# A change to a kernel

A Trainium2 kernel in raw Bass. Each change is traced through the code before it is run; then its result is given, and at the end why.

## The inputs

From the reference program:

~~~python
kernel_name = 'mk_adaln_attn_ffn_d2_seqx_r8_2f8465'
~~~

The reference program's inputs, by name, type and shape:

~~~text
x: float32 [16, 128, 128]
itok_B_0_7: int32 [16]
fside_Bx2_0: float32 [16, 2]
condB_angle: float32 [16]
condB_zX: float32 [16]
condB_zY: float32 [16]
condB_zR: float32 [16]
itok_B_0_2: int32 [16]
L0_cond_weight: float32 [8, 128, 128]
L0_cond_bias: float32 [8, 128]
L0_attn_W_key: float32 [16, 128, 64]
L0_attn_W_query: float32 [16, 128, 64]
L0_attn_W_values: float32 [16, 128, 64]
L0_attn_W_output: float32 [16, 64, 128]
L0_attn_Bias_key: float32 [16, 64]
L0_attn_Bias_query: float32 [16, 64]
L0_attn_Bias_values: float32 [16, 64]
L0_attn_Bias_output: float32 [128]
L0_ffn_Wqkv: float32 [6, 128, 3072]
L0_ffn_q_scale: float32 [6, 64]
L0_ffn_k_scale: float32 [6, 64]
L0_ffn_Wo: float32 [6, 1024, 128]
L0_ffn_ln_g: float32 [6, 128]
L0_ffn_ln_b: float32 [6, 128]
L0_ffn_W1: float32 [6, 128, 682]
L0_ffn_b1: float32 [6, 682]
L0_ffn_W2: float32 [6, 341, 128]
L0_ffn_b2: float32 [6, 128]
L1_attn_Wq: float32 [128, 128]
L1_attn_Wk: float32 [128, 128]
L1_attn_Wv: float32 [128, 256]
L1_attn_Wg: float32 [128, 256]
L1_attn_Wgk1: float32 [128, 16]
L1_attn_Wgk2: float32 [16, 128]
L1_attn_bgk2: float32 [128]
L1_attn_Wo: float32 [256, 128]
L1_attn_rms_w: float32 [64]
L1_cond2_expert_wi: float32 [4, 128, 512]
L1_cond2_expert_wo: float32 [4, 512, 128]
L1_cond2_share_wi: float32 [3, 128, 512]
L1_cond2_share_wo: float32 [3, 512, 128]
L1_cond2_gate_vecs: float32 [3, 4]
L1_cond2_gate_w1: float32 [512, 128]
L1_cond2_gate_w2: float32 [128, 4]
L1_ffn_Wg: float32 [128, 8]
L1_ffn_bg: float32 [8]
L1_ffn_W1: float32 [8, 128, 128]
L1_ffn_b1: float32 [8, 128]
L1_ffn_W2: float32 [8, 128, 128]
L1_ffn_b2: float32 [8, 128]
~~~

## The kernel

This version passes the check below. Parts that the changes do not touch are left out, as marked.

~~~python
from contextlib import ExitStack
import numpy as np
import concourse.bass as bass
from concourse import mybir
F32 = mybir.dt.float32
BF16 = mybir.dt.bfloat16
I32 = mybir.dt.int32
ALU = mybir.AluOpType
ACT = mybir.ActivationFunctionType
AX = mybir.AxisListType
B = 16
P = 128
N = B * P
HALF = P // 2
CH = 4
CW = CH * P
NCH = B // CH
HEADS, HD = 16, 64
GROUPS = 4
GH = HEADS // GROUPS
GV = GH * HD
TICKS = B * GROUPS
DEPTH = 6
LOCAL = DEPTH * TICKS
WINDOW = 32
INNER = int(P * 4 * 2 / 3)
FCH = [(0, P), (P, P), (2 * P, INNER - 2 * P)]
SUBJ = 8
MASKED = -1e30
LOWEST = -3e38
L2_EPS = 1e-12 ** 2
LN_EPS = 1e-5
FILL = 1e-10
SIDE, WIN = 16, 32
TILES = P // SIDE
QUADS = P // WIN
RG_STEPS = TILES // 2
RG_GROUPS = 2 * TILES
RG_LATE = 5
LINE = P + WIN
RG_SIZE = 2600 * LINE
FAR = P + SIDE
GRID = (P - 1) / P
SLOPES = 4
FIRST_GATHER = 11
CENTRE = (P - 1) / 2
ROUND = 1.5 * 2.0 ** 23
TWO_PI = (6.28125, 0.0019350051879882812, 3.0199159795074593e-07)
PI_BELOW = 3.1415925
GLH, GLK, GLV, RANK = 4, 32, 64, 16
GATE_NORM = 16.0
TYPES, F, FJ, NEXP = 3, 512, 4, 7
PAIRS, JOBS, MJOBS = B // 2, 5 * B, NCH * 8
ME = 8
M_FIRST = 62
GLA_AHEAD, GLA_LENGTH = 4, 25
C_SCORE, C_V, C_EXP, C_TURN, C_ATTEND, C_OUT, C_ADD = 1, 2, 2, 3, 4, 5, 6
C_BIAS, C_SUBJECT = 3, 2
C_SLOTS = TICKS + C_ADD
L_QKV, L_ROPE, L_COS, L_SUM, L_TURN, L_SCORE, L_V, L_MOVE, L_EXP, L_PROB, L_PROJ = 1, 2, 3, 4, 5, 6, 5, 6, 7, 8, 9
FFN_FIRST, FFN_EVERY = TICKS // NCH + L_PROJ, TICKS // NCH
F_SHIFT, F_MEAN, F_SQUARE, F_VAR, F_SPREAD, F_GATE, F_GELU, F_UP, F_DOWN = 0, 1, 2, 3, 6, 7, 10, 11, 14
TAIL, SLOTS = LOCAL + L_PROJ, LOCAL + L_PROJ + FFN_EVERY + 2
TYPED = FFN_FIRST + F_GELU + 1 + 4 * FFN_EVERY
LOAD_UP, LOAD_DOWN = 17, 20
LATER = {0: (1, 2), 1: (2, 1), 8: (10, 0), 9: (10, 1)}
SLOT_V = ((0, 1), (0, 0), (1, 1))
BAND = 2 * WINDOW
GB = GH * BAND
SPANS = ((0, 0, BAND), (WINDOW, BAND, BAND + WINDOW), (BAND, BAND + WINDOW, P))
BLOCKS = ((0, 0), (0, WINDOW), (WINDOW, 2 * WINDOW), (2 * WINDOW, 3 * WINDOW))
R_CB, R_LNG, R_LNB, R_B2, R_MB1, R_GK, R_BO = 0, 8, 14, 20, 26, 34, 35
R_B1 = 36
R_QK = R_B1 + 6 * DEPTH
R_BV = R_QK + 4 * GROUPS
ROWS = R_BV + HEADS * HD // P
RG_PHASE = 4 + len(TWO_PI)
RG_CONST = 2 + TILES + SIDE + B + 1 + 3 * SIDE
# ... lines 79 to 197 left out
class AttentionSemaphores:
    def __init__(self, sem):
# ... lines 200 to 219 left out
        self.v_spread = sem("attn_v_spread")
        self.o_ready = sem("attn_o_ready")
        self.p_scaled = sem("attn_p_scaled")
        self.oT_moved = sem("attn_oT_moved")
# ... lines 224 to 227 left out
def build(nc, d, out):
    with ExitStack() as ctx:
        def sb(name, shape, dt=F32):
            return ctx.enter_context(nc.sbuf_tensor(name, shape, dt))
        def sem(name):
            return ctx.enter_context(nc.semaphore(name))
        bank = [ctx.enter_context(nc.psum_tensor(f"bank{i}", [P, 512], F32)) for i in range(6)]
        scores = ctx.enter_context(nc.psum_tensor("scores", [P, 2, 512], F32))
# ... lines 236 to 244 left out
        XT = sb("XT", [P, N])
        ZT = sb("ZT", [P, N])
# ... lines 247 to 314 left out
        rg_images = nc.dram_tensor("rg_images", (RG_SIZE,), F32, kind="Internal").ap()
# ... lines 316 to 374 left out
        def up_of(e):
            return e_up_w[:, e * F:(e + 1) * F] if e < 4 else share_up[:, (e - 4) * F:(e - 3) * F]
        def down_of(e):
            return e_down_w[:, e * F:(e + 1) * F].rearrange("p (j e) -> p j e", j=FJ) if e < 4 \
                else share_down[:, e - 4, :, :]
# ... lines 380 to 382 left out
        def heads(ap):
            return ap.rearrange("p (h e) -> p h e", e=HD)
        def over(ap, shape, axis):
            return ap.unsqueeze(axis).to_broadcast(shape)
        def live(t):
            return 0 <= t < LOCAL
        @block.sync
        def _(sp):
# ... lines 391 to 436 left out
            def load_attention(src_qkv):
                for i in range(2):
                    sp.dma_start(wqk[:, :, i, :], src_qkv[:, i * HEADS * HD:(i + 1) * HEADS * HD]
                                 .rearrange("e (g n) -> e g n", g=GROUPS)).then_inc(s.wqkv_loaded, 16)
                sp.dma_start(wv[:, :], src_qkv[:, 2 * HEADS * HD:3 * HEADS * HD]).then_inc(s.wqkv_loaded, 16)
            def load_wo(src):
                sp.dma_start(wo[:, :, :], src.rearrange("(c p) e -> p c e", p=P)).then_inc(s.wo_loaded, 16)
            def load_up(up):
                sp.dma_start(w1[:, :], up).then_inc(s.wffn_loaded, 16)
            def load_down(dn):
                sp.dma_start(w2[:, 0:2, :], dn[0:2 * P, :].rearrange("(j p) e -> p j e", p=P))\
                    .then_inc(s.wffn_loaded, 16)
                sp.dma_start(w2[0:FCH[2][1], 2, :], dn[2 * P:INNER, :]).then_inc(s.wffn_loaded, 16)
# ... lines 450 to 488 left out
            for t in range(LOCAL + 32):
                if live(t):
                    near, far = vt[t % 3], vx[t % 2]
                    sp.wait_ge(a.v_moved, TICKS + t + 1)
                    sp.wait_ge(a.o_ready, TICKS + t - 1)
                    if t:
                        sp.wait_ge(a.v_spread, 64 * t)
# ... lines 496 to 535 left out
        def causal(t):
            return 0 <= t < TICKS
        def projected(u, delay):
            t = u - delay
            return t // GROUPS if causal(t) and t % GROUPS == GROUPS - 1 else None
        def subject_of(u):
            b, rest = divmod(u + C_SUBJECT, GROUPS)
            return b if rest == 0 and 0 < b < B else None
        def pe_causal(pe):
            def subject_product(b):
                pe.wait_ge(s.wsel_ready, b + 1)
                if b == 2:
                    pe.wait_ge(a.vbias_added, 1)
                if b >= 3:
                    pe.wait_ge(a.added, b - 2)
                pe.matmul(cond_ps, wsel[:, b % 2, 0:P], XT[:, b * P:(b + 1) * P], start=True, stop=True)\
                    .then_inc(s.cond_ready, 1)
            def queries(t):
                b, g = divmod(t, GROUPS)
                if g == 0:
                    pe.wait_ge(s.ys_ready, b + 1)
                if t >= 2:
                    pe.wait_ge(a.qkT_moved, t - 1)
                for c in range(4):
                    mm = pe.matmul(qk_ps[t % 2][:, c * P:(c + 1) * P], wqk[:, g, c // 2, c % 2 * P:(c % 2 + 1) * P],
                                   ys[b % 2], start=True, stop=True)
                mm.then_inc(a.qk_ready, 1)
            def turn_probs(t):
                pe.wait_ge(a.p_scaled, t + 1)
                if t:
                    pe.wait_ge(a.pT_moved, t)
                for h in range(GH):
                    mm = pe.transpose(pT_ps[:, h * P:(h + 1) * P], pr[t % 2][:, h * P:(h + 1) * P], ident[:, :])
                mm.then_inc(a.pT_ready, 1)
            def values(t):
                b, g = divmod(t, GROUPS)
                if t:
                    pe.wait_ge(a.v_moved, t)
                pe.matmul(v_ps, ys[b % 2], wv[:, g * GV:(g + 1) * GV], start=True, stop=True).then_inc(a.v_ready, 1)
# ... lines 575 to 589 left out
            def attend(t):
                pe.wait_ge(a.pT_moved, t + 1)
                pe.wait_ge(a.v_moved, t + 1)
                if t:
                    pe.wait_ge(a.oT_moved, t)
                for h in range(GH):
                    at, row, col = (h % 2 * 2 + h // 2) * P, h % 2 * HD, h // 2 * P
                    mm = pe.matmul(oT_ps[row:row + HD, col:col + P], vt[t % GROUPS][:, h * HD:(h + 1) * HD],
                                   pT[t % 2][:, at:at + P], start=True, stop=True)
                mm.then_inc(a.o_ready, 1)
            def project(b):
                pe.wait_ge(a.oT_moved, GROUPS * (b + 1))
                pe.wait_ge(s.ys_ready, min(b + 3, B))
                for c in range(8):
                    mm = pe.matmul(y_ps, wo[:, c, :], oT[b % 2][:, c * P:(c + 1) * P], start=(c == 0), stop=(c == 7))
                mm.then_inc(a.y_ready, 1)
            def value_bias():
                pe.wait_ge(s.wo_loaded, 16)
                pe.wait_ge(s.ys_ready, 2)
                for c in range(8):
                    mm = pe.matmul(y_ps[:, 0:1], wo[:, c, :], cols[:, R_BV + c:R_BV + c + 1],
                                   start=(c == 0), stop=(c == 7))
                mm.then_inc(a.vbias_summed, 1)
            subject_product(0)
            for u in range(C_SLOTS):
                if causal(u):
                    queries(u)
# ... lines 617 to 620 left out
                if causal(u - C_SCORE):
                    score(u - C_SCORE)
                if causal(u - C_ATTEND):
                    attend(u - C_ATTEND)
                b = projected(u, C_OUT)
                if b is not None:
# ... lines 627 to 632 left out
        def dve_causal(dve):
            def move_queries(t):
                g = t % GROUPS
                dve.wait_ge(a.qk_ready, t + 1)
                if t >= 2:
                    dve.wait_ge(a.sc_ready, t - 1)
                bias = cols[:, R_QK:R_QK + 4 * GROUPS].rearrange("p (i g c) -> p i g c", i=2, g=GROUPS)[:, :, g, :]
                dve.tensor_tensor(qkT[t % 2][:, :].rearrange("p (i c n) -> p i c n", i=2, c=2),
                                  qk_ps[t % 2][:, :].rearrange("p (i c n) -> p i c n", i=2, c=2),
                                  over(bias, [P, 2, 2, P], 3), ALU.add).then_inc(a.qkT_moved, 1)
            def inverse(t):
                dve.wait_ge(a.exp_ready, t + 1)
                if t >= 2:
                    dve.wait_ge(a.p_scaled, t - 1)
                dve.reciprocal(rec[t % 2][:, :], sums[t % 2][:, :]).then_inc(a.rec_ready, 1)
            def maximum(t):
                dve.wait_ge(a.sc_ready, t + 1)
                if t >= 2:
                    dve.wait_ge(a.exp_ready, t - 1)
                filled = t1[t % 2][:, :]
                dve.scalar_tensor_tensor(filled.rearrange("p (r n) -> p r n", r=2), sc_ps, HD ** -0.5,
                                         over(fill[:, :], [P, 2, 2 * P], 1), ALU.mult, ALU.max).then_inc(a.kept, 1)
                dve.wait_ge(a.kept, t + 1)
                dve.tensor_reduce(negmax[t % 2][:, :].rearrange("p (r a) -> p r a", r=2),
                                  filled.rearrange("p (r a k) -> p r a k", r=2, a=2), AX.X, ALU.max,
                                  negate=True).then_inc(a.negmax_ready, 1)
            def add(b):
                dve.wait_ge(a.y_ready, b + 1)
                at = slice(b * P, (b + 1) * P)
                dve.scalar_tensor_tensor(XT[:, at], y_ps, cols[:, R_BO:R_BO + 1], XT[:, at], ALU.add, ALU.add)\
                    .then_inc(a.added, 1)
            for u in range(C_SLOTS + 1):
                b = projected(u, C_ADD)
                if b is not None:
# ... lines 667 to 679 left out
        def act_causal(act):
            def turn_subject(b):
                act.wait_ge(s.cond_ready, b + 1)
                if b >= 2:
                    act.wait_ge(a.v_ready, GROUPS * (b - 1))
                act.activation(ys[b % 2], cond_ps, ACT.Identity, bias=wsel[:, b % 2, P:P + 1]).then_inc(s.ys_ready, 1)
            def outputs(t):
                b, g = divmod(t, GROUPS)
                act.wait_ge(a.o_ready, t + 1)
                if g == 0 and b >= 2:
                    act.wait_ge(a.y_ready, b - 1)
                act.copy(oT[b % 2][:, g * GV:(g + 1) * GV], oT_ps).then_inc(a.oT_moved, 1)
            def probs(t):
                act.wait_ge(a.negmax_ready, t + 1)
                if t >= 2:
                    act.wait_ge(a.pT_ready, t - 1)
                    act.wait_ge(a.rec_ready, t - 1)
                for h in range(GH):
                    ex = act.activation(pr[t % 2][:, h * P:(h + 1) * P], t1[t % 2][:, h * P:(h + 1) * P], ACT.Exp,
                                        bias=negmax[t % 2][:, h:h + 1], scale=1.0,
                                        accum_out=sums[t % 2][:, h:h + 1])
                ex.then_inc(a.exp_ready, 1)
            def move_probs(t):
                act.wait_ge(a.pT_ready, t + 1)
                if t >= 2:
                    act.wait_ge(a.o_ready, t - 1)
                act.copy(pT[t % 2][:, :], pT_ps[:, :]).then_inc(a.pT_moved, 1)
            def move_values(t):
                act.wait_ge(a.v_ready, t + 1)
                if t >= GROUPS:
                    act.wait_ge(a.o_ready, t - GROUPS + 1)
                act.copy(vt[t % GROUPS][:, :], v_ps).then_inc(a.v_moved, 1)
            turn_subject(0)
            for u in range(C_SLOTS):
                if causal(u - C_OUT):
                    outputs(u - C_OUT)
# ... lines 716 to 718 left out
                    move_probs(u - C_TURN)
                if causal(u - C_V):
                    move_values(u - C_V)
                b = subject_of(u)
                if b is not None:
                    turn_subject(b)
        def pool_choose(pool, b):
            if b >= 2:
                pool.wait_ge(s.ys_ready, b - 1)
            who = pool.value_load(subject[0:1, b:b + 1], min_val=0, max_val=SUBJ - 1)
            pool.tensor_copy(wsel[:, b % 2, :], condT[:, bass.ds(who, 1), :]).then_inc(s.wsel_ready, 1)
        def pool_scale(pool, t):
            pool.wait_ge(a.rec_ready, t + 1)
            p = pr[t % 2][:, :].rearrange("p (h k) -> p h k", h=GH)
            pool.tensor_tensor(p, p, over(rec[t % 2][:, :], [P, GH, P], 2), ALU.mult).then_inc(a.p_scaled, 1)
        def rigid_phase(dve):
            dve.wait_ge(s.rg_params, 48)
            small = [0]
            def seq(ins):
                small[0] += 1
                ins.then_inc(s.rg_steps, 1)
                dve.wait_ge(s.rg_steps, small[0])
            seq(dve.tensor_scalar(phase[:, 0, :], angle[:, :], np.pi / 2, None, ALU.add))
            seq(dve.tensor_copy(phase[:, 1, :], angle[:, :]))
            seq(dve.tensor_scalar(turns[:, :, :], phase[:, :, :], 1 / (2 * np.pi), ROUND, ALU.mult, ALU.add))
            seq(dve.tensor_scalar(turns[:, :, :], turns[:, :, :], -ROUND, None, ALU.add))
            for part in TWO_PI:
                seq(dve.scalar_tensor_tensor(phase[:, :, :], turns[:, :, :], -part, phase[:, :, :],
                                             ALU.mult, ALU.add))
            dve.tensor_scalar(phase[:, :, :], phase[:, :, :], PI_BELOW, -PI_BELOW, ALU.min, ALU.max)\
                .then_inc(s.rg_tables, 1)
        def rigid_tables(dve):
            small = [0]
            def seq(ins):
                small[0] += 1
                ins.then_inc(s.rg_steps, 1)
                dve.wait_ge(s.rg_steps, RG_PHASE + small[0])
            seq(dve.tensor_scalar(shift[:, :, :], offset[:, :, :], GRID, CENTRE, ALU.mult, ALU.add))
            dve.wait_ge(s.rg_wave, 1)
            seq(dve.tensor_scalar(step[:, 0:2, :], wave[:, :, :], GRID, None, ALU.mult))
            cos, sin = step[:, 0, :], step[:, 1, :]
            lines = [rg_line[:, i * B * TILES:(i + 1) * B * TILES].rearrange("p (b t) -> p b t", b=B) for i in range(2)]
            ends_ = [rg_line[:, 2 * B * TILES + i * B * 2:2 * B * TILES + (i + 1) * B * 2]
                     .rearrange("p (b h) -> p b h", b=B) for i in range(2)]
            for i, (by_row, by_col) in enumerate(((sin, cos), (cos, sin))):
                seq(dve.tensor_tensor(ends_[i], over(by_row, [P, B, 2], 2), over(rg_row_centre, [P, B, 2], 1), ALU.mult))
                seq(dve.tensor_tensor(lines[i], over(by_col, [P, B, TILES], 2), over(rg_col_centre, [P, B, TILES], 1),
                                      ALU.mult))
                seq(dve.tensor_tensor(lines[i], over(shift[:, :, 1 - i], [P, B, TILES], 2), lines[i],
                                      ALU.add if i == 0 else ALU.subtract))
                seq(dve.tensor_tensor(rg_centre[:, i, :].rearrange("p (b t h) -> p b t h", b=B, t=TILES),
                                      over(lines[i], [P, B, TILES, 2], 3), over(ends_[i], [P, B, TILES, 2], 2), ALU.add))
            seq(dve.tensor_scalar(rg_near[:, :, :], rg_centre[:, :, :], -float(SIDE), float(FAR), ALU.max, ALU.min))
            seq(dve.tensor_scalar(rg_near[:, :, :], rg_near[:, :, :], ROUND, None, ALU.add))
            seq(dve.tensor_scalar(rg_near[:, :, :], rg_near[:, :, :], -ROUND, None, ALU.add))
            for i in range(2):
                seq(dve.scalar_tensor_tensor(rg_from[:, i, :], rg_centre[:, i, :], rg_back, rg_near[:, i, :],
                                             ALU.add, ALU.subtract))
            seq(dve.scalar_tensor_tensor(rg_spot, rg_near[:, 0, :], float(LINE), rg_near[:, 1, :], ALU.mult, ALU.add))
            by_image = rg_spot.rearrange("p (b g) -> p b g", b=B)
            seq(dve.tensor_tensor(by_image, by_image, over(rg_base, [P, B, RG_GROUPS], 2), ALU.add))
            seq(dve.tensor_copy(rg_index, rg_spot))
            for i, by_row in enumerate((sin, cos)):
                seq(dve.tensor_tensor(rg_along[:, i, :].rearrange("p (b j) -> p b j", b=B), over(by_row, [P, B, SIDE], 2),
                                      over(rg_local, [P, B, SIDE], 1), ALU.mult))
            dve.sem_inc(s.rg_tables, 1)
        def pe_images(pe):
            def cut(k):
                b, step = divmod(k, RG_STEPS)
                if step == 0:
                    pe.wait_ge(s.rg_got[b % 3], (b // 3 + 1) * 16 * RG_GROUPS)
                pe.wait_ge(s.rg_xhat, k + 1)
                for u in range(2):
                    n = 2 * k + u
                    if n >= 4:
                        pe.wait_ge(s.rg_prod, n - 3)
                    for half in range(2):
                        g = 2 * (2 * step + u) + half
                        at = (2 * u + half) * SIDE * SIDE
                        for i in range(QUADS):
                            mine = slice(i * WIN, (i + 1) * WIN)
                            mm = pe.matmul(bank[n % 4][mine, half * SIDE * SIDE:(half + 1) * SIDE * SIDE],
                                           rg_win[mine, b, g, :], rg_hx[k % 2][mine, at:at + SIDE * SIDE],
                                           start=True, stop=True)
                    mm.then_inc(s.rg_cut, 1)
            def place(k):
                b, part = divmod(k, RG_STEPS)
                if part == 0:
                    pe.wait_ge(s.rg_prod, 2 * RG_STEPS * (b + 1))
                    if b >= 2:
                        pe.wait_ge(s.rg_moved, b - 1)
                for j in range(part * SIDE // RG_STEPS, (part + 1) * SIDE // RG_STEPS):
                    for half in range(2):
                        for two in range(2):
                            rows_ = slice(two * HALF, (two + 1) * HALF)
                            to = (2 * half + two) * WIN
                            mm = pe.matmul(bank[4 + b % 2][to:to + WIN, 0:P],
                                           rg_place[rows_, SIDE - j:SIDE - j + WIN],
                                           rg_prod_sb[b % 2][rows_, half, j, :, :].rearrange("p t u -> p (t u)"),
                                           start=(j == 0), stop=(j == SIDE - 1), skip_group_check=True)
                if part == RG_STEPS - 1:
                    mm.then_inc(s.rg_placed, 1)
            for k in range(B * RG_STEPS + RG_LATE):
                if k < B * RG_STEPS:
                    cut(k)
                if k >= RG_LATE:
                    place(k - RG_LATE)
        def dve_images(dve):
            def hats(k):
                b, step = divmod(k, RG_STEPS)
                if step == 0:
                    dve.wait_ge(s.rg_slopes, b + 1)
                if k >= 2:
                    dve.wait_ge(s.rg_prod, 2 * (k - 1))
                for m in range(3):
                    col = b * RG_GROUPS + 4 * step + m
                    add = dve.tensor_scalar(rg_hy[k % 2][:, m * SIDE * SIDE:(m + 1) * SIDE * SIDE],
                                            rg_slope[b % SLOPES][:, 1, :], rg_from[:, 1, col:col + 1], None, ALU.add)
                add.then_inc(s.rg_yarg, 1)
                dve.wait_ge(s.rg_yarg, k + 1)
                bits = rg_hy[k % 2][:, 0:3 * SIDE * SIDE].bitcast(I32)
                dve.tensor_scalar(bits, bits, 0x7FFFFFFF, None, ALU.bitwise_and).then_inc(s.rg_yabs, 1)
                dve.wait_ge(s.rg_yabs_last, k + 1)
                dve.wait_ge(s.rg_yabs, k + 1)
                dve.tensor_scalar(rg_hy[k % 2], rg_hy[k % 2], 1.0, -1.0, ALU.min, ALU.add).then_inc(s.rg_yhat, 1)
            def prods(k):
                b, step = divmod(k, RG_STEPS)
                dve.wait_ge(s.rg_yhat, k + 1)
                if step == 0 and b >= 2:
                    dve.wait_ge(s.rg_placed, b - 1)
                for u in range(2):
                    n = 2 * k + u
                    dve.wait_ge(s.rg_cut, n + 1)
                    dve.tensor_tensor(rg_prod_sb[b % 2][:, :, :, 2 * step + u, :],
                                      bank[n % 4][:, :].rearrange("p (h j t) -> p h j t", h=2, j=SIDE),
                                      rg_hy[k % 2][:, u * CW:(u + 1) * CW].rearrange("p (h j t) -> p h j t", h=2, j=SIDE),
                                      ALU.mult).then_inc(s.rg_prod, 1)
            hats(0)
            for k in range(B * RG_STEPS):
                if k + 1 < B * RG_STEPS:
                    hats(k + 1)
                prods(k)
        def act_images(act):
            def hats(k):
                b, step = divmod(k, RG_STEPS)
                if step == 0:
                    act.wait_ge(s.rg_slopes, b + 1)
                if k >= 2:
                    act.wait_ge(s.rg_cut, 2 * (k - 1))
                for m in range(4):
                    col = b * RG_GROUPS + 4 * step + m
                    size = act.activation(rg_hx[k % 2][:, m * SIDE * SIDE:(m + 1) * SIDE * SIDE],
                                          rg_slope[b % SLOPES][:, 0, :], ACT.Abs, bias=rg_from[:, 0, col:col + 1])
                size.then_inc(s.rg_xabs, 1)
                act.wait_ge(s.rg_xabs, k + 1)
                act.activation(rg_hx[k % 2], rg_hx[k % 2], ACT.Relu, bias=1.0, scale=-1.0).then_inc(s.rg_xhat, 1)
                if k >= 2:
                    act.wait_ge(s.rg_prod, 2 * (k - 1))
                act.activation(rg_hy[k % 2][:, 3 * SIDE * SIDE:], rg_slope[b % SLOPES][:, 1, :], ACT.Abs,
                               bias=rg_from[:, 1, col:col + 1]).then_inc(s.rg_yabs_last, 1)
            def move(b):
                act.wait_ge(s.rg_placed, b + 1)
                act.copy(ZT[:, b * P:(b + 1) * P], bank[4 + b % 2][:, 0:P]).then_inc(s.rg_moved, 1)
            for k in range(B * RG_STEPS):
                hats(k)
                if k >= 2 * RG_STEPS + 2 and k % RG_STEPS == 2:
                    move(k // RG_STEPS - 2)
            move(B - 2)
            move(B - 1)
        def pool_slopes(pool, b):
            if b >= SLOPES:
                pool.wait_ge(s.rg_xabs, RG_STEPS * (b - SLOPES + 1))
                pool.wait_ge(s.rg_yarg, RG_STEPS * (b - SLOPES + 1))
                pool.wait_ge(s.rg_yabs_last, RG_STEPS * (b - SLOPES + 1))
            if b == 2:
                pool.wait_ge(a.o_ready, TICKS)
            by_tile = lambda ap: ap.rearrange("p (j t) -> p j t", j=SIDE)
            sin, cos = [rg_along[:, i, b * SIDE:(b + 1) * SIDE] for i in range(2)]
            pool.tensor_tensor(by_tile(rg_slope[b % SLOPES][:, 0, :]), over(sin, [P, SIDE, SIDE], 2), over(cos, [P, SIDE, SIDE], 1),
                               ALU.add)
            pool.tensor_tensor(by_tile(rg_slope[b % SLOPES][:, 1, :]), over(cos, [P, SIDE, SIDE], 2), over(sin, [P, SIDE, SIDE], 1),
                               ALU.subtract).then_inc(s.rg_slopes, 1)
        def pool_gather(pool, n):
            b, g = divmod(n, RG_GROUPS)
            if g == 0:
                pool.wait_ge(s.rg_stored[b % 2], (b // 2 + 1) * 16)
                if b >= 3:
                    pool.wait_ge(s.rg_got[b % 3], b // 3 * 16 * RG_GROUPS)
            pool.indirect_dma_start(rg_win[:, b, g, :], None, rg_images.unsqueeze(1),
                                    bass.IndirectOffsetOnAxis(rg_index[:, n:n + 1], 0)).then_inc(s.rg_got[b % 3], 16)
        def pool_images(pool):
            done = 0
            pool_choose(pool, 0)
            for u in range(C_SLOTS):
                if u % GROUPS == 0 and u // GROUPS + 1 < B:
                    pool_choose(pool, u // GROUPS + 1)
                if causal(u - C_EXP):
                    pool_scale(pool, u - C_EXP)
                if u == FIRST_GATHER:
                    pool.wait_ge(s.rg_tables, 2)
                if u >= FIRST_GATHER:
                    for n in range(2 + (u % GROUPS == 0) + 2 * (u >= TICKS + 2)):
                        pool_gather(pool, done)
                        done += 1
                if TICKS <= u < TICKS + 2:
                    pool_slopes(pool, u - TICKS)
            for b in range(2, SLOPES):
                pool_slopes(pool, b)
            for k in range(B * RG_STEPS):
                b, step = divmod(k, RG_STEPS)
                if k and (done < B * RG_GROUPS or step == 1):
                    pool.wait_ge(s.rg_prod, 2 * k)
                for n in range(min(2, B * RG_GROUPS - done)):
                    pool_gather(pool, done)
                    done += 1
                if step == 1 and SLOPES <= b + SLOPES - 1 < B:
                    pool_slopes(pool, b + SLOPES - 1)
        def ffn_step(u):
            c, step = divmod(u - FFN_FIRST, FFN_EVERY)
            return (c, step) if 0 <= c < DEPTH * NCH else (None, None)
        def ffn_last(u):
            c, step = divmod(u - FFN_FIRST - F_DOWN - 2, FFN_EVERY)
            return c if step == 0 and 0 <= c < DEPTH * NCH else None
        def projections(u, place):
            for t in range(max(u - L_PROJ - 2, 0), u - L_PROJ + 1):
                step = (t + L_PROJ - FFN_FIRST) % FFN_EVERY if t + L_PROJ >= FFN_FIRST else 2
                to, where = LATER.get(step, (step, 2))
                if live(t) and (t + L_PROJ + to - step, where) == (u, place):
                    yield t
        def bursts(u):
            return ffn_step(u)[1] == F_GELU
        def types_dve(dve, part):
            step_no = [0 if part == 0 else 4 + TYPES]
            def ordered(ins):
                step_no[0] += 1
                ins.then_inc(s.e_steps, 1)
                dve.wait_ge(s.e_steps, step_no[0])
            tw = typew[:, :].rearrange("p (t e) -> p t e", t=TYPES)
            if part == 0:
                dve.wait_ge(s.e_loaded, 16 * 9)
                ordered(dve.tensor_reduce(typem[:, :], tw, AX.X, ALU.max))
                ordered(dve.tensor_tensor(tw, tw, over(typem[:, :], [P, TYPES, 4], 2), ALU.subtract))
                ordered(dve.tensor_scalar(typew[:, :], typew[:, :], 10.0, None, ALU.mult))
                dve.sem_inc(s.e_arg, 1)
                ordered(dve.tensor_copy(typef[:, :], typei[:, :]))
                for t in range(TYPES):
                    ordered(dve.tensor_scalar(is_type[:, :, t], typef[:, :], float(t), None, ALU.is_equal))
                return
            dve.wait_ge(s.e_exp, 1)
            ordered(dve.tensor_reduce(typem[:, :], tw, AX.X, ALU.add))
            ordered(dve.reciprocal(typem[:, :], typem[:, :]))
            ordered(dve.tensor_tensor(tw, tw, over(typem[:, :], [P, TYPES, 4], 2), ALU.mult))
            by_type = pick[:, :].rearrange("p (b t) -> p b t", b=B)
            for i in range(2):
                ordered(dve.tensor_tensor(by_type, is_type[:, :, :], over(typew[:, i:i + 11:5], [P, B, TYPES], 1),
                                          ALU.mult))
                dve.tensor_reduce(type_scale[:, :, i], by_type, AX.X, ALU.add).then_inc(s.e_typed, 1)
                dve.wait_ge(s.e_typed, i + 1)
        def pe_local(pe):
            def turn_probs(t, u):
                pe.wait_ge(a.p_scaled, TICKS + t + 1)
                pe.wait_ge(a.pT_moved, TICKS + t)
                pe.wait_ge(a.v_moved, TICKS + min(u - 1 - L_V, LOCAL - 1) + 1)
                for r in range(2):
                    mm = pe.transpose(pTl_ps[:, r * P:(r + 1) * P], pr[t % 2][:, r * P:(r + 1) * P], ident[:, :])
                mm.then_inc(a.pT_ready, 1)
            def queries(t):
                l, b, g = t // TICKS, t // GROUPS, t % GROUPS
                if g == 0:
                    pe.wait_ge(s.xs_ready, 2 * b + 2)
                if l:
                    pe.wait_ge(s.wqkv_loaded, 16 * 12 + 128 * (l - 1) + 16 * (g + 1))
                if t >= 2:
                    pe.wait_ge(a.normed, t - 1)
                pe.matmul(qk_ps[t % 2][:, :], xs[b % 2][:, :], wqk[:, g, :, :].rearrange("p i n -> p (i n)"),
                          start=True, stop=True).then_inc(a.qk_ready, 1)
            def turn_queries(t):
                pe.wait_ge(a.qr_ready, t + 1)
                pe.wait_ge(a.qkT_moved, TICKS + t)
                for c in range(4):
                    mm = pe.transpose(turn_ps[:, c * P:(c + 1) * P], qr[t % 2][:, c * P:(c + 1) * P], ident[:, :])
                mm.then_inc(a.qkT_ready, 1)
            def project(t):
                l, b, g = t // TICKS, t // GROUPS, t % GROUPS
                pe.wait_ge(a.oT_moved, TICKS + t + 1)
                pe.wait_ge(s.wo_loaded, 32 + (64 * (l - 1) + 16 * (g + 1) if l else 0))
                if g == 0:
                    pe.wait_ge(a.added, B + b)
                for c in range(2):
                    mm = pe.matmul(yl_ps, wo[:, 2 * g + c, :], oT[b % 2][:, (2 * g + c) * P:(2 * g + c + 1) * P],
                                   start=(g == 0 and c == 0), stop=(g == GROUPS - 1 and c == 1))
                mm.then_inc(a.y_ready, 1)
            def score(t, u):
                pe.wait_ge(a.qkT_moved, TICKS + t + 1)
                pe.wait_ge(a.exp_ready, TICKS + t)
                if live(u - 1 - L_PROB):
                    pe.wait_ge(a.oT_moved, TICKS + u - L_PROB)
                st = qkT[t % 2]
                for r in range(2):
                    pe.matmul(sl_ps[:, r, :].rearrange("p (a k) -> p a k", a=2), ident16[:, :],
                              over(local_mask[:, :], [P, 2, BAND], 1), start=True, stop=False, skip_group_check=True)
                for pair in range(2):
                    for key, lo in BLOCKS:
                        for r in range(2):
                            row = slice(r * HD, (r + 1) * HD)
                            mm = pe.matmul(sl_ps[lo:lo + WINDOW, r, pair * BAND:(pair + 1) * BAND],
                                           st[row, pair * P + lo:pair * P + lo + WINDOW],
                                           st[row, (2 + pair) * P + key:(2 + pair) * P + key + BAND],
                                           start=False, stop=True, skip_group_check=True)
                mm.then_inc(a.sc_ready, 1)
            def attend(t, u):
                pe.wait_ge(a.pT_moved, TICKS + t + 1)
                pe.wait_ge(a.v_spread, 64 * (t + 1))
                pe.wait_ge(a.oT_moved, TICKS + t)
                if live(u - L_EXP):
                    pe.wait_ge(a.exp_ready, TICKS + u - L_EXP + 1)
                for k, (_, lo, hi) in enumerate(SPANS):
                    for r in range(2):
                        for pair in range(2):
                            row = slice(pair * HD, (pair + 1) * HD)
                            at = SLOT_V[k][pair] * P + r * HD
                            values = vt[t % 3] if k == 2 * pair else vx[t % 2]
                            mm = pe.matmul(ol_ps[r * HD:(r + 1) * HD, pair, lo:hi], values[row, at:at + HD],
                                           pT[t % 2][row, r * P + lo:r * P + hi],
                                           start=True, stop=True, skip_group_check=True)
                mm.then_inc(a.o_ready, 1)
            def values(t):
                l, b, g = t // TICKS, t // GROUPS, t % GROUPS
                pe.wait_ge(a.v_moved, TICKS + t)
                pe.wait_ge(a.pT_moved, TICKS + max(t + L_V - L_PROB + 1, 0))
                if l:
                    pe.wait_ge(s.wqkv_loaded, 16 * 12 + 128 * (l - 1) + 64 + 16 * (g + 1))
                pe.matmul(vl_ps, xs[b % 2][:, :], wv[:, g * GV:(g + 1) * GV], start=True, stop=True)\
                    .then_inc(a.v_ready, 1)
            def ffn(c, step):
                l = c // NCH
                if step == F_MEAN:
                    pe.wait_ge(s.lf_shifted, 2 * (c + 1))
                    if c:
                        pe.wait_ge(s.lf_state, c)
                    pe.matmul(ffn_ps[:, :], mean_w[:, :], xf[c % 2][:, :], start=True, stop=True).then_inc(s.lf_mean, 1)
                if step == F_VAR:
                    pe.wait_ge(s.lf_squared, c + 1)
                    for j in range(CH):
                        mm = pe.matmul(ffn_ps[:, j:j + 1], xq[:, j * P:(j + 1) * P], mean_w[:, 0:1],
                                       start=True, stop=True)
                    mm.then_inc(s.lf_var, 1)
                if step == F_SPREAD:
                    pe.wait_ge(s.lf_rstd, c + 1)
                    for j in range(CH):
                        mm = pe.transpose(ffn_ps[:, j * P:(j + 1) * P], xr[:, j:j + 1].to_broadcast([P, P]), ident[:, :])
                    mm.then_inc(s.lf_spread, 1)
                j = step - F_GATE
                if 0 <= j < 3:
                    o, w = FCH[j]
                    if j == 0:
                        pe.wait_ge(s.wffn_loaded, l * 48 + 16)
                        pe.wait_ge(s.lf_xn, c + 1)
                    else:
                        pe.wait_ge(s.lf_gate, 3 * c + j)
                    pe.matmul(ffn_ps[0:w, :], w1[:, INNER + o:INNER + o + w], xn[:, :], start=True, stop=True)\
                        .then_inc(s.lf_h, 1)
                j = step - F_UP
                if 0 <= j < 3:
                    o, w = FCH[j]
                    if j == 0:
                        pe.wait_ge(s.lf_gate, 3 * c + 3)
                    else:
                        pe.wait_ge(s.lf_gated, 3 * c + j)
                    pe.matmul(ffn_ps[0:w, :], w1[:, o:o + w], xn[:, :], start=True, stop=True).then_inc(s.lf_h, 1)
                if 0 <= step - F_DOWN < 2:
                    down(c, step - F_DOWN)
            def down(c, j):
                l, w = c // NCH, FCH[j][1]
                if j == 0:
                    pe.wait_ge(s.lf_gated, 3 * c + 3)
                    pe.wait_ge(s.wffn_loaded, l * 48 + 48)
                mm = pe.matmul(ffn_ps[:, :], w2[0:w, j, :], hg[j][0:w, :], start=(j == 0), stop=(j == 2))
                if j == 2:
                    mm.then_inc(s.lf_y, 1)
            pe.wait_ge(s.wqkv_loaded, 16 * 12)
            def slot(u):
                if live(u - L_QKV):
                    queries(u - L_QKV)
                if live(u - L_PROB):
                    turn_probs(u - L_PROB, u)
                for t in projections(u, 0):
                    project(t)
                if live(u - L_TURN):
                    turn_queries(u - L_TURN)
                for t in projections(u, 1):
                    project(t)
                c, step = ffn_step(u)
                if c is not None:
                    ffn(c, step)
                c = ffn_last(u)
                if c is not None:
                    down(c, 2)
                if live(u - L_V):
                    values(u - L_V)
                if live(u - L_SCORE):
                    score(u - L_SCORE, u)
# ... lines 1121 to 1127 left out
        def dve_local(dve):
            def tables(l):
                if l >= 2:
                    dve.wait_ge(a.roped_s, (l - 1) * TICKS)
                    dve.wait_ge(a.roped_c, (l - 1) * TICKS)
                if_scale = qkscale[:, l, :, :]
                dve.tensor_tensor(tabc[l % 2][:, :, :], ropec[:, :, :], if_scale, ALU.mult).then_inc(s.tables_ready, 1)
                for f in range(2):
                    mine, other = slice(f * HD // 2, (f + 1) * HD // 2), slice((1 - f) * HD // 2, (2 - f) * HD // 2)
                    dve.tensor_tensor(tabs[l % 2][:, :, mine], ropes[:, :, mine], if_scale[:, :, other], ALU.mult)\
                        .then_inc(s.tables_ready, 1)
# ... lines 1139 to 1177 left out
            def state(c):
                l, at = c // NCH, slice(c % NCH * CW, (c % NCH + 1) * CW)
                dve.wait_ge(s.lf_y, c + 1)
                dve.scalar_tensor_tensor(ZT[:, at], ffn_ps[:, :], cols[:, R_B2 + l:R_B2 + l + 1], ZT[:, at],
                                         ALU.add, ALU.add).then_inc(s.lf_state, 1)
            def add(t):
                if live(t) and t % GROUPS == GROUPS - 1:
                    b = t // GROUPS
                    dve.wait_ge(a.y_ready, B + t + 1)
                    at = slice(b % B * P, (b % B + 1) * P)
                    dve.tensor_tensor(ZT[:, at], yl_ps, ZT[:, at], ALU.add).then_inc(a.added, 1)
            tables(0)
            def turned(t):
                if live(t):
                    dve.wait_ge(a.roped_c, t + 1)
                    dve.wait_ge(a.roped_s, t + 1)
                    if t >= 2:
                        dve.wait_ge(a.qkT_ready, t - 1)
                    dve.tensor_tensor(qr[t % 2][:, :], t1[t % 2][:, :], t2[t % 2][:, :], ALU.add)\
                        .then_inc(a.qr_ready, 1)
# ... lines 1198 to 1208 left out
            def inverse(t):
                if live(t):
                    dve.wait_ge(a.exp_ready, TICKS + t + 1)
                    dve.wait_ge(a.p_scaled, TICKS + t - 1)
                    dve.reciprocal(rec[t % 2][:, :], sums[t % 2][:, :]).then_inc(a.rec_ready, 1)
            def normed(t):
                if live(t):
                    dve.wait_ge(a.rs_ready, t + 1)
                    if t >= 2:
                        dve.wait_ge(a.roped_c, t - 1)
                        dve.wait_ge(a.roped_s, t - 1)
                    dve.tensor_tensor(heads(qn[t % 2][:, :]), heads(qk_ps[t % 2][:, :]),
                                      over(rs[t % 2][:, :], [P, 8, HD], 2), ALU.mult).then_inc(a.normed, 1)
            def summed(t):
                if live(t):
                    dve.wait_ge(a.squared, t + 1)
                    if t >= 2:
                        dve.wait_ge(a.clamped, t - 1)
                    dve.tensor_reduce(ss[t % 2][:, :, 0], heads(sq[t % 2][:, :]), AX.X, ALU.add).then_inc(a.summed, 1)
                    if t >= 2:
                        dve.wait_ge(a.rs_ready, t - 1)
                    dve.wait_ge(a.summed, t + 1)
                    dve.tensor_reduce(ssc[t % 2][:, :], ss[t % 2][:, :, :], AX.X, ALU.max).then_inc(a.clamped, 1)
            def maximum(t, u):
                if live(t):
                    dve.wait_ge(a.sc_ready, TICKS + t + 1)
                    if live(u - L_PROB):
                        dve.wait_ge(a.o_ready, TICKS + u - L_PROB + 1)
                    dve.wait_ge(a.exp_ready, TICKS + t - 1)
                    dve.tensor_reduce(negmax[t % 2][:, :].rearrange("p (r a) -> p r a", r=2),
                                      sl_ps.rearrange("p r (a k) -> p r a k", a=2), AX.X, ALU.max, negate=True)\
                        .then_inc(a.negmax_ready, 1)
            def pT_copy(t):
                if live(t):
                    dve.wait_ge(a.pT_ready, TICKS + t + 1)
                    dve.wait_ge(a.o_ready, TICKS + t - 1)
                    dve.tensor_copy(pT[t % 2][:, 0:GB], pTl_ps).then_inc(a.pT_moved, 1)
            def slot(u):
                t = u - L_PROJ
                if live(t) and bursts(u - 1):
                    b, g = t // GROUPS, t % GROUPS
                    dve.wait_ge(a.o_ready, TICKS + t + 1)
                    if g == 0:
                        dve.wait_ge(a.y_ready, B + max(t - GROUPS, 0))
# ... lines 1253 to 1281 left out
                if live(t) and bursts(u):
                    dve.wait_ge(a.v_ready, TICKS + t + 1)
                    dve.wait_ge(a.o_ready, TICKS + t - 2)
                    dve.wait_ge(a.v_spread, 64 * (t - 2))
                    dve.tensor_copy(vt[t % 3][:, :], vl_ps).then_inc(a.v_moved, 1)
# ... lines 1287 to 1293 left out
        def act_local(act):
            def shift(to, of, edge):
                act.copy(to[0:HALF, :], of[0:HALF, :]).then_inc(edge, 1)
                lag = lambda ap: ap.rearrange("p (b t) -> p b t", t=P)
                act.copy(lag(to[HALF:P, :])[:, :, 1:P], lag(of[HALF:P, :])[:, :, 0:P - 1]).then_inc(edge, 1)
# ... lines 1299 to 1315 left out
            def slot(u):
                t = u - L_MOVE
                if live(t) and not bursts(u - 1):
                    act.wait_ge(a.v_ready, TICKS + t + 1)
                    act.wait_ge(a.o_ready, TICKS + t - 2)
                    act.wait_ge(a.v_spread, 64 * max(t - 2, 0))
                    act.copy(vt[t % 3][:, :], vl_ps).then_inc(a.v_moved, 1)
# ... lines 1323 to 1336 left out
                if live(t) and not bursts(u) and not bursts(u - 1):
                    act.wait_ge(a.pT_ready, TICKS + t + 1)
                    act.wait_ge(a.o_ready, TICKS + t - 1)
                    act.copy(pT[t % 2][:, 0:GB], pTl_ps).then_inc(a.pT_moved, 1)
                t = u - L_PROJ
                if live(t) and not bursts(u - 1):
                    b, g = t // GROUPS, t % GROUPS
                    act.wait_ge(a.o_ready, TICKS + t + 1)
                    if g == 0:
                        act.wait_ge(a.y_ready, B + max(t - GROUPS, 0))
# ... lines 1347 to 1411 left out
        def sections(ap):
            return ap.rearrange("p (b c t) -> p b c t", b=CH, c=2)
        def seqs_of(ap):
            return ap.rearrange("p (b t) -> p b t", b=CH)
        def gla_at(n):
            for c in range(NCH):
                step = n - 20 * (c - 1) + GLA_AHEAD
                if 0 <= step < GLA_LENGTH:
                    yield c, step
        def sequence_at(step, first):
            j, rest = divmod(step - first, 2)
            return j if rest == 0 and 0 <= j < CH else None
        LATE = range(-20 - GLA_AHEAD, JOBS)
        def local_at(n):
            u = TAIL + n - LATE.start
            return u if u < SLOTS else None
# ... lines 1428 to 1494 left out
        def late_ordered(dve, ins):
            late_steps[0] += 1
            ins.then_inc(s.g_steps, 1)
            dve.wait_ge(s.g_steps, late_steps[0])
        def by_head(ap):
            return ap.rearrange("p (h e) -> p h e", h=GLH)
        def gla_scale(dve, c, j):
            k = c * CH + j
            dve.wait_ge(s.g_rms, k + 1)
            dve.tensor_tensor(by_head(gon[j % 2]), by_head(g_o_ps[:, 0:GLH * GLV]),
                              over(grs[j % 2][:, :], [P, GLH, GLV], 2), ALU.mult).then_inc(s.g_o_read, 1)
# ... lines 1506 to 1510 left out
            def ordered(ins):
                late_ordered(dve, ins)
# ... lines 1513 to 1631 left out
        def gla_pool(pool, c, step):
            j = sequence_at(step, 14)
            if j is not None:
                k = c * CH + j
                pool.wait_ge(s.g_mean, k + 1)
                pool.tensor_tensor(grs[j % 2][:, :], gss[j % 2][:, :], neg_half[:, 0:GLH], ALU.pow).then_inc(s.g_rms, 1)
        def gate_at(n):
            i, step = divmod(n - 10, 10)
            return (i, step) if n >= 10 else (None, None)
        def parts_of(i):
            return e_out[i % 2].rearrange("p (k u t) -> p k u t", k=4, u=2)
# ... lines 1643 to 1688 left out
            def hidden(i):
                pe.wait_ge(s.e_copied, 2 * i + 2)
                for k in range(4):
                    mm = pe.matmul(hid_ps, gw1[:, k, :], parts_of(i)[:, k, :, 0], start=(k == 0), stop=(k == 3))
                mm.then_inc(s.e_gate_made, 1)
            def logits(i):
                pe.wait_ge(s.e_gate_read, 2 * i + 1)
                for u in range(2):
                    mm = pe.matmul(logit_ps[:, 4 * u:4 * u + 4], gate_hid[:, u:u + 1].to_broadcast([P, P]), gw2[:, :],
                                   start=True, stop=True)
                mm.then_inc(s.e_gate_made, 1)
# ... lines 1700 to 1725 left out
        def relu_waits(eng, n):
            eng.wait_ge(s.e_up, n + 1)
            if n:
                eng.wait_ge(s.e_relu, n)
            if n >= 2:
                eng.wait_ge(s.e_down, n - 1)
        def late_dve(dve, local):
            def ordered(ins):
                late_ordered(dve, ins)
            def relu(n):
                i, r = divmod(n, 10)
                relu_waits(dve, n)
                if r < 4:
                    dve.tensor_scalar(e_h[n % 2], bank[n % 2][:, :], type_scale[:, 2 * i + r // 2, r % 2:r % 2 + 1], 0.0,
                                      ALU.mult, ALU.max).then_inc(s.e_relu, 1)
                else:
                    dve.tensor_scalar(e_h[n % 2], bank[n % 2][:, :], 0.0, None, ALU.max).then_inc(s.e_relu, 1)
            def hidden(i):
                dve.wait_ge(s.e_gate_made, 2 * i + 1)
                dve.tensor_scalar(gate_hid[:, :], e_out_ps[1][:, 0:2], 0.0, None, ALU.max).then_inc(s.e_gate_read, 1)
            def logits(i):
                dve.wait_ge(s.e_gate_made, 2 * i + 2)
                logit = e_out_ps[1][:, 8:16].rearrange("p (u k) -> p u k", u=2)
                ordered(dve.tensor_reduce(gate_max[:, :], logit, AX.X, ALU.max))
                dve.tensor_tensor(gate_p[:, :, :], logit, over(gate_max[:, :], [P, 2, 4], 2), ALU.subtract)\
                    .then_inc(s.e_gate_read, 1)
            def weigh(i):
                dve.wait_ge(s.e_exp, i + 2)
                ordered(dve.tensor_reduce(gate_max[:, :], gate_p[:, :, :], AX.X, ALU.add))
                ordered(dve.reciprocal(gate_max[:, :], gate_max[:, :]))
                ordered(dve.tensor_tensor(gate_p[:, :, :], gate_p[:, :, :], over(gate_max[:, :], [P, 2, 4], 2), ALU.mult))
# ... lines 1757 to 1767 left out
            def final(c):
                at = slice(c * CW, (c + 1) * CW)
                dve.wait_ge(s.lf_state, (DEPTH - 1) * NCH + c + 1)
                dve.tensor_tensor(XT[:, at], XT[:, at], ZT[:, at], ALU.add).then_inc(s.x_final, 1)
# ... lines 1772 to 1809 left out
            def relu(n):
                i, r = divmod(n, 10)
                relu_waits(act, n)
                if r < 4:
                    act.wait_ge(s.e_typed, 2)
                act.activation(e_h[n % 2], bank[n % 2][:, :], ACT.Relu,
                               scale=type_scale[:, 2 * i + r // 2, r % 2:r % 2 + 1] if r < 4 else 1.0)\
                    .then_inc(s.e_relu, 1)
            def stage(i, half):
                act.wait_ge(s.e_down, 10 * i + 6 + 4 * half)
                if i >= 2 and half == 0:
                    act.wait_ge(s.e_moved, 2 * (i - 1))
                act.copy(e_out[i % 2][:, half * 4 * P:(half + 1) * 4 * P], e_out_ps[half][:, :]).then_inc(s.e_copied, 1)
            def soften(i):
                act.wait_ge(s.e_gate_read, 2 * i + 2)
                act.activation(gate_p[:, :, :], gate_p[:, :, :], ACT.Exp).then_inc(s.e_exp, 1)
# ... lines 1826 to 1843 left out
        def choose(pool, b):
            if b >= 2:
                pool.wait_ge(s.e_down, (b // 2 - 1) * 10 + b % 2 * 2 + 2)
            who = pool.value_load(etype[0:1, b:b + 1], min_val=0, max_val=TYPES - 1)
            pool.tensor_copy(e_sel[b % 2][:, 0:2 * F], e_up_w[:, bass.ds(who * F, 2 * F)]).then_inc(s.e_chosen, 1)
            pool.tensor_copy(e_sel[b % 2][:, 2 * F:4 * F], e_down_w[:, bass.ds(who * F, 2 * F)]).then_inc(s.e_chosen, 1)
# ... lines 1850 to 1865 left out
        def chunk(c):
            return slice(c * CW, (c + 1) * CW)
        def spot_of(c):
            return scores[:, min(c, 1), :]
        def y_of(c):
            return scores[:, 0, :] if c % 2 == 0 else bank[5][:, :]
        def moe_logits(pe, c):
            pe.wait_ge(s.e_moved, CH * c + CH)
            for j in range(CH):
                mm = pe.matmul(spot_of(c)[:, j * ME:(j + 1) * ME], ZT[:, (CH * c + j) * P:(CH * c + j + 1) * P],
                               m_gate[:, :], start=True, stop=True)
            mm.then_inc(s.m_logit, 1)
        def moe_turn(pe, c):
            pe.wait_ge(s.m_onehot, c + 1)
            for j in range(CH):
                mm = pe.transpose(spot_of(c)[0:ME, j * P:(j + 1) * P], m_hot[:, j * ME:(j + 1) * ME], ident[:, :])
            mm.then_inc(s.m_turned, 1)
# ... lines 1883 to 1896 left out
            def down(k):
                c, e = divmod(k, ME)
                if e == 0:
                    if c >= 2:
                        pe.wait_ge(s.m_added, c - 1)
                    pe.matmul(y_of(c), m_b2[:, :], m_hotT[:, :], start=True, stop=False)
                pe.wait_ge(s.m_masked, k + 1)
                mm = pe.matmul(y_of(c), m_w2[:, e * P:(e + 1) * P], m_h[k % 2][:, :], start=False, stop=(e == ME - 1))
                if e == ME - 1:
                    mm.then_inc(s.m_y, 1)
            def turn_out(c):
                pe.wait_ge(s.m_added, c + 1)
                pe.wait_ge(s.e_moved, B)
                if c:
                    pe.wait_ge(s.out_ready, c)
                for j in range(CH):
                    mm = pe.transpose(bank[4][:, j * P:(j + 1) * P], XT[:, (CH * c + j) * P:(CH * c + j + 1) * P],
                                      ident[:, :])
                mm.then_inc(s.out_turned, 1)
# ... lines 1916 to 1929 left out
            def ordered(ins):
                step_no[0] += 1
                ins.then_inc(s.m_steps, 1)
                dve.wait_ge(s.m_steps, c * 3 + step_no[0])
# ... lines 1934 to 1950 left out
        def moe_hot(dve, c):
            dve.wait_ge(s.m_zeroed, 2)
            dve.wait_ge(s.m_turned, c + 1)
            dve.tensor_copy(m_hotT[0:ME, :], spot_of(c)[0:ME, :]).then_inc(s.m_hot, 1)
            dve.tensor_copy(m_hot16[c % 2][0:ME, :], spot_of(c)[0:ME, :]).then_inc(s.m_hot, 1)
        def moe_dve(dve):
            def masked(k):
                dve.wait_ge(s.m_gelu, k + 1)
                if k >= 2:
                    dve.wait_ge(s.m_up, k + 1)
                dve.tensor_tensor(m_h[k % 2][:, :], m_g[k % 2][:, :], bank[2 + k % 2][:, :], ALU.mult)\
                    .then_inc(s.m_masked, 1)
            def added(c):
                dve.wait_ge(s.m_y, c + 1)
                dve.tensor_tensor(XT[:, chunk(c)], XT[:, chunk(c)], y_of(c), ALU.add).then_inc(s.m_added, 1)
# ... lines 1966 to 1976 left out
            def leave(c):
                act.wait_ge(s.out_turned, c + 1)
                act.copy(ZT[:, chunk(c)], bank[4][:, :]).then_inc(s.out_ready, 1)
# ... lines 1980 to 2081 left out
def constants():
# ... lines 2083 to 2106 left out
    return {
# ... lines 2108 to 2116 left out
        "c_fill": np.tile(np.where(lag < 0, FILL, LOWEST).astype(f), (1, 2)),
# ... lines 2118 to 2121 left out
def kernel(**inputs):
# ... lines 2123 to 2126 left out
    for name, a in {**inputs, **constants()}.items():
        a = np.ascontiguousarray(a)
        arrays[f"in_{name}"] = a
        drams[name] = nc.dram_tensor(f"in_{name}", a.shape, mybir.dt.from_np(a.dtype), kind="ExternalInput").ap()
    out = nc.dram_tensor("out", (B, P, P), F32, kind="ExternalOutput").ap()
# ... lines 2132 to 2135 left out
~~~

## The check

Each version is built for the chip and then run in the instruction-level simulator with its race detector on. The run must end, and the outputs must be finite and agree with the reference within bounds. A version can fail by a data race, a semaphore race, a deadlock, NaN or inf, wrong values, a read of memory that it has not written, or a refusal by the build. The simulator fills memory that was never written with NaN and refuses most reads of bytes that still belong to an earlier tile.

## Change 1, to the kernel above

~~~diff
--- before.py
+++ after.py
@@ -916,8 +916,10 @@
                     pool_scale(pool, u - C_EXP)
                 if u == FIRST_GATHER:
                     pool.wait_ge(s.rg_tables, 2)
+                if TICKS + 2 <= u < C_SLOTS:
+                    pool.wait_ge(a.o_ready, u - C_ATTEND)
                 if u >= FIRST_GATHER:
-                    for n in range(2 + (u % GROUPS == 0) + 2 * (u >= TICKS + 2)):
+                    for n in range(2 + (u % 2 == 0 and u < TICKS + 2)):
                         pool_gather(pool, done)
                         done += 1
                 if TICKS <= u < TICKS + 2:
~~~

### Trace

1. The diff has two hunks' worth of edits, both in `pool_images`.
 - It adds `pool.wait_ge(a.o_ready, u - C_ATTEND)` under `TICKS + 2 <= u < C_SLOTS`. This touches semaphore `attn o_ready` on the Pool queue.
 - It changes the gather count per slot from `2 + (u % GROUPS == 0) + 2 * (u >= TICKS + 2)` to `2 + (u % 2 == 0 and u < TICKS + 2)`. This touches `done`, `rg_win[:, b, g, :]`, `rg_index[:, n:n+1]`, `rg_got[b % 3]` and `rg_stored[b % 2]`.

2. The constants are TICKS = 16·4 = 64, C_SLOTS = 64 + 6 = 70, C_ATTEND = 4 and FIRST_GATHER = 11. The new wait runs for u = 66, 67, 68 and 69, with thresholds 62, 63, 64 and 65.

3. Gather counts, old: u = 11..69 is 59 slots, so 118. The multiples of 4 from 12 to 68 add 15, and u = 66..69 add 8, which gives 141. New: 118, plus even u from 12 to 64, which is 27, gives 145. The later loop issues `min(2, B * RG_GROUPS - done)` per k for 64 values of k. It needs 111 more and has room for 128, so all 256 gathers are still issued and n never exceeds 255.

4. Does the later loop still feed `cut` in time? `cut` waits for `(b // 3 + 1) * 16 * RG_GROUPS` on `rg_got[b % 3]`. 145 gathers cover images 0 to 8. In the later loop the wait is `rg_prod >= 2 * k`, and two gathers follow each. Image 9 is complete at n = 159, reached by k = 7, which needs only image 1's products. There is no cycle here, and the margin is larger than before.

5. Does the faster pace break the reuse of `rg_got`? At g == 0 with b >= 3, the Pool waits for `b // 3 * 16 * RG_GROUPS`, which is the full count of the previous image on that semaphore. For b = 3 (n = 48) this is 256 = 16·16. Increments of two images on one semaphore stay separated, which the wait itself closes. The stores behind `rg_stored` are in left-out lines, as is the allocation of `rg_win`. Whether gathers 124 to 136, now issued before u = 66, touch shared bytes cannot be told.

6. Who increments `a.o_ready`? In the printed lines there are two places: `attend` in `pe_causal`, under `causal(u - C_ATTEND)`, and `attend` in `pe_local`. The causal one runs for t = 0..63, once each, for a total of 64. Thresholds 62, 63 and 64 are met by causal ticks 61, 62 and 63.

7. Can the Pool meet those three without a cycle? Causal attend(63) needs `pT_moved` 64, then `pT_ready` 64, then `p_scaled` 64. `pool_scale(63)` is issued at u = 65 (C_EXP = 2), before the first new wait. The first three waits therefore pass.

8. The fourth wait, at u = 69, asks for 65. The 65th increment can come only from local `attend(0)`. That one does `pe.wait_ge(a.pT_moved, TICKS + t + 1)` = 65. The 65th `pT_moved` follows `pT_ready` 65 (`wait_ge(a.pT_ready, TICKS + t + 1)`), which comes from local `turn_probs(0)`. That waits for `a.p_scaled, TICKS + t + 1` = 65.

9. Could `p_scaled` reach 65 while the Pool is stopped at u = 69? The printed increment is in `pool_scale`, and `pool_images` calls it only for causal t, 64 times in all. A further one would have to come from later on the same Pool queue; `pool_local` is left out. The Trainium skill's PSUM page says the GpSimd queue is strict FIFO, so a stopped wait holds back what follows it.

10. A second path checks this independently of `pool_local`. `pe_images` at b = 9 waits for all 16 gathers of image 9. Before the u = 69 wait only 143 gathers are issued, ending at n = 142 in image 8. Image 9 and later images are never gathered, `rg_prod` stops, and ZT is never finished by `act_images`. Local attention adds into ZT after the images. The call order of the phases is left out, but the cycle of step 9 does not need it.

11. Does the passing code agree that 64 is the full causal count? `pool_slopes` for b == 2 waits for `a.o_ready, TICKS`, which is 64, and it comes later in program order. This matches: 65 is one beyond everything produced before the local phase.

12. The new wait at u = 69 is off the end by one and cannot be satisfied on any schedule. Possible sharing of `rg_win` by early gathers is unseen and would be a lesser, uncertain matter. The forecast is that the Pool queue stops at u = 69 while PE, waiting for gathers and scaled probabilities, stops behind it: a deadlock.

Verdict before the run: it deadlocks (chance of passing: 3 in 100).

### Result

The version deadlocked.

~~~text
DeadlockException: Deadlock detected!
simulate(): machine quiescent with 5 timeline(s) still parked — deadlock:
  Core 0: PE waits for ACT, ACT waits for PL, PL waits for PE.
  Core 0: PE is stuck at I-5346 (EventSemaphore, just before kernel.py:800): rg_xhat (Sem138) is 8 and must be >= 9. ACT I-46593 (Activation, kernel.py:874) would add 1, but comes 5 instructions after I-46587, where ACT is stuck; 55 more instructions would add to it.
  Core 0: ACT is stuck at I-46587 (EventSemaphore, just before kernel.py:870): rg_slopes (Sem136) is 2 and must be >= 3. PL I-57505 (TensorTensor, kernel.py:899) would add 1, but comes 6 instructions after I-57496, where PL is stuck; 13 more instructions would add to it.
  Core 0: PL is stuck at I-57496 (RegisterMove, just before kernel.py:907): attn_o_ready (Sem241) is 64 and must be >= 65. PE I-7562 (Matmult, kernel.py:1043) would add 1, but comes 2054 instructions after I-5346, where PE is stuck; 383 more instructions would add to it.
  Core 0: DVE is stuck at I-33094 (EventSemaphore, just before kernel.py:835): rg_slopes (Sem136) is 2 and must be >= 3. PL I-57505 (TensorTensor, kernel.py:899) would add 1, but comes 6 instructions after I-57496, where PL is stuck; 13 more instructions would add to it.
  Core 0: SP is stuck at I-167 (DMACopy, kernel.py:470): rg_moved (Sem146) is 0 and must be >= 16. ACT I-46615 (TensorCopy, kernel.py:881) would add 1, but comes 19 instructions after I-46587, where ACT is stuck; 15 more instructions would add to it.
~~~

## Trying a fix

Steps 8 and 12 found it: PL holds `attn_o_ready` at 64 and needs 65, the u = 69 threshold. PE, stuck on `rg_xhat`, holds the next increment behind it. The repair must cap the threshold at `TICKS`; a cap keeps the change's four paced slots and its gather counts.

~~~diff
--- before.py
+++ after.py
@@ -918,5 +918,5 @@
                     pool.wait_ge(s.rg_tables, 2)
                 if TICKS + 2 <= u < C_SLOTS:
-                    pool.wait_ge(a.o_ready, u - C_ATTEND)
+                    pool.wait_ge(a.o_ready, min(u - C_ATTEND, TICKS))
                 if u >= FIRST_GATHER:
                     for n in range(2 + (u % 2 == 0 and u < TICKS + 2)):
~~~

The thresholds become 62, 63, 64 and 64, all supplied by causal `attend`, so the Pool queue reaches `pool_slopes` for b = 2. The 145 early gathers leave 111 for a loop with room for 128. The risk is that gathers 143 and 144, now issued at u = 69 without a wait on `rg_prod`, write bytes still in use under a left-out allocation. The run met no race before them, so passing is likely. Chance of passing: 84 in 100.

The patched version passed the check.

The run confirms that a threshold capped at `TICKS` ends the deadlock and that 145 early gathers pass; the patched version was not run on a chip. The patch cures the fault, with every gather kept in its slot. "four paced slots" claims too much: u = 69 repeats u = 68's 64 and adds no order. So "must cap" is too strict: leaving out the wait at u = 69 would order the same things. Of its two gathers, n = 143 closes image 8 and n = 144 opens image 9.

## Why change 1 failed

A wait is lost when its increment lies behind work that needs later instructions of the waiting queue. This rule comes from the code and the message. Before the change, Pool's only printed wait on `o_ready` in these phases asked for `TICKS`, the full causal count. A chip would hang too (not run): the Trainium skill's page on debugging hangs lists unsatisfiable waits as a cause.

The trace in hindsight. Step 8 decided it: u = 69 asks for 65, while step 6 counts 64. The cause is right, the path partly wrong.

Step 10, "`pe_images` at b = 9 waits": with 143 gathers issued, n = 143 of image 8 is missing, so `cut` would lack gathers at b = 8 already. PE in fact stops earlier, at image 2, on `rg_xhat`.

Step 12, "PE, waiting for gathers and scaled probabilities": PE waits for `rg_xhat`. Step 11 named `pool_slopes` for b == 2 as later in the queue but did not follow it to ACT, which waits there for `rg_slopes` 3 before it can give PE the ninth `rg_xhat`.

Step 10's phase order rested on left-out lines; the message confirms that local attention follows. On step 5's doubt about early gathers: the patched version also issues 137 before u = 66 and passed, which settles it for the simulator only.

To carry over. When a wait is added, compute its threshold for every trip that runs it, the last included, and compare each with the increments available before that point. Then see which later instructions of the waiting queue the next producer needs.
